# Rescheduling of the MoE expert blocks inside the scan-step groups, with the first block's row transpose and the initial expert loads moved into the preceding group

A Trainium2 kernel in raw Bass, reviewed for correctness before it was run.

## The reference

~~~python
import numpy as np
import jax
import jax.numpy as jnp
def _softmax(x, axis=-1):
    return jax.nn.softmax(x, axis=axis)
def _gelu(x):
    return jax.nn.gelu(x, approximate=True)
def _silu(x):
    return jax.nn.silu(x)
def _sigmoid(x):
    return jax.nn.sigmoid(x)
def _layernorm(x, axis=-1, eps=1e-05):
    m = jnp.mean(x, axis=axis, keepdims=True)
    v = jnp.var(x, axis=axis, keepdims=True)
    return (x - m) / jnp.sqrt(v + eps)
def _scatter_add(tgt, idx, src, axis=0):
    return tgt.at[idx].add(src)
def _segment_sum(src, seg, n):
    return jax.ops.segment_sum(src, seg, n)
kernel_name = 'mk_prb_d1_jaxref_r4_14a4fa'
def setup_inputs(seed: int=0):
    np.random.seed(seed)
    _w = jnp.asarray
    def _L0_attn_setup():
        import math
        import jax, jax.numpy as jnp
        import numpy as np
        D_MODEL = 256
        D_STATE = 16
        D_CONV = 4
        EXPAND = 2
        D_INNER = D_MODEL * EXPAND
        B_SZ = 2
        L_SEQ = 512
        DT_MIN = 0.001
        DT_MAX = 0.1
        def _silu(v):
            return v * jax.nn.sigmoid(v)
        def _mamba(x, in_proj_w, conv_w, conv_b, x_proj_w, dt_proj_w, dt_proj_b, A_log, D, out_proj_w):
            xz = jnp.einsum('bld,ed->ble', x, in_proj_w)
            x_in, z = jnp.split(xz, 2, axis=-1)
            xc = jnp.swapaxes(x_in, 1, 2)
            xc = jax.lax.conv_general_dilated(xc, conv_w, window_strides=(1,), padding=[(D_CONV - 1, 0)], dimension_numbers=('NCH', 'OIH', 'NCH'), feature_group_count=D_INNER)
            xc = xc + conv_b[None, :, None]
            x_in = _silu(jnp.swapaxes(xc, 1, 2))
            dbc = jnp.einsum('bld,ed->ble', x_in, x_proj_w)
            delta_in = dbc[..., :D_INNER]
            Bp = dbc[..., D_INNER:D_INNER + D_STATE]
            Cp = dbc[..., D_INNER + D_STATE:]
            delta = jax.nn.softplus(jnp.einsum('bld,ed->ble', delta_in, dt_proj_w) + dt_proj_b)
            A = -jnp.exp(A_log)
            def step(h, inp):
                dt, bt, ct, xt = inp
                dA = jnp.exp(dt[:, :, None] * A[None])
                h = dA * h + dt[:, :, None] * bt[:, None, :] * xt[:, :, None]
                y = jnp.einsum('bds,bs->bd', h, ct) + D * xt
                return (h, y)
            tm = lambda a: jnp.swapaxes(a, 0, 1)
            h0 = jnp.zeros((x.shape[0], D_INNER, D_STATE), x.dtype)
            _, y = jax.lax.scan(step, h0, (tm(delta), tm(Bp), tm(Cp), tm(x_in)))
            y = jnp.swapaxes(y, 0, 1)
            return jnp.einsum('ble,de->bld', y * _silu(z), out_proj_w)
        key = jax.random.key(seed)
        ks = jax.random.split(key, 8)
        def lin(k, out_f, in_f):
            return jax.random.normal(k, (out_f, in_f), jnp.float32) / np.sqrt(in_f)
        x = jax.random.normal(ks[0], (B_SZ, L_SEQ, D_MODEL), jnp.float32)
        in_proj_w = lin(ks[1], 2 * D_INNER, D_MODEL)
        conv_w = jax.random.normal(ks[2], (D_INNER, 1, D_CONV), jnp.float32) / np.sqrt(D_CONV)
        conv_b = jnp.zeros((D_INNER,), jnp.float32)
        x_proj_w = lin(ks[3], 2 * D_STATE + D_INNER, D_INNER)
        dt_proj_w = lin(ks[4], D_INNER, D_INNER)
        dt = jnp.exp(jax.random.uniform(ks[5], (D_INNER,), jnp.float32) * (math.log(DT_MAX) - math.log(DT_MIN)) + math.log(DT_MIN))
        dt_proj_b = dt + jnp.log(-jnp.expm1(-dt))
        A_log = jnp.log(jnp.tile(jnp.arange(1, D_STATE + 1, dtype=jnp.float32), (D_INNER, 1)))
        D = jnp.ones((D_INNER,), jnp.float32)
        out_proj_w = lin(ks[6], D_MODEL, D_INNER)
        return dict(x=x, in_proj_w=in_proj_w, conv_w=conv_w, conv_b=conv_b, x_proj_w=x_proj_w, dt_proj_w=dt_proj_w, dt_proj_b=dt_proj_b, A_log=A_log, D=D, out_proj_w=out_proj_w)
    _L0_attn_in = _L0_attn_setup()
    def _L0_ffn_setup():
        import jax, jax.numpy as jnp
        import numpy as np
        TOP_K = 2
        key = jax.random.key(seed)
        k1, k2, k3, k4 = jax.random.split(key, 4)
        B, N, D, E, F = (4, 512, 256, 8, 1024)
        x = jax.random.normal(k1, (B, N, D), dtype=jnp.float32)
        gate_w = jax.random.normal(k2, (D, E), dtype=jnp.float32) * D ** (-0.5)
        w1 = jax.random.normal(k3, (E, D, F), dtype=jnp.float32) * D ** (-0.5)
        w2 = jax.random.normal(k4, (E, F, D), dtype=jnp.float32) * F ** (-0.5)
        return {'x': x, 'gate_w': gate_w, 'w1': w1, 'w2': w2}
    _L0_ffn_in = _L0_ffn_setup()
    _d = {'L0_attn_x': _L0_attn_in['x'], 'L0_attn_in_proj_w': _L0_attn_in['in_proj_w'], 'L0_attn_conv_w': _L0_attn_in['conv_w'], 'L0_attn_conv_b': _L0_attn_in['conv_b'], 'L0_attn_x_proj_w': _L0_attn_in['x_proj_w'], 'L0_attn_dt_proj_w': _L0_attn_in['dt_proj_w'], 'L0_attn_dt_proj_b': _L0_attn_in['dt_proj_b'], 'L0_attn_A_log': _L0_attn_in['A_log'], 'L0_attn_D': _L0_attn_in['D'], 'L0_attn_out_proj_w': _L0_attn_in['out_proj_w'], 'L0_ffn_gate_w': _L0_ffn_in['gate_w'], 'L0_ffn_w1': _L0_ffn_in['w1'], 'L0_ffn_w2': _L0_ffn_in['w2']}
    _x0 = _d['L0_attn_x']
    _d['L0_attn_x'] = jax.random.normal(jax.random.fold_in(jax.random.key(seed), 1), (1, 4096, 256), dtype=_x0.dtype)
    del _x0
    return _d
def reference(L0_attn_x, L0_attn_in_proj_w, L0_attn_conv_w, L0_attn_conv_b, L0_attn_x_proj_w, L0_attn_dt_proj_w, L0_attn_dt_proj_b, L0_attn_A_log, L0_attn_D, L0_attn_out_proj_w, L0_ffn_gate_w, L0_ffn_w1, L0_ffn_w2):
    def _L0_attn_ref(x, in_proj_w, conv_w, conv_b, x_proj_w, dt_proj_w, dt_proj_b, A_log, D, out_proj_w):
        import math
        import jax, jax.numpy as jnp
        import numpy as np
        D_MODEL = 256
        D_STATE = 16
        D_CONV = 4
        EXPAND = 2
        D_INNER = D_MODEL * EXPAND
        B_SZ = 2
        L_SEQ = 512
        DT_MIN = 0.001
        DT_MAX = 0.1
        def _silu(v):
            return v * jax.nn.sigmoid(v)
        def _mamba(x, in_proj_w, conv_w, conv_b, x_proj_w, dt_proj_w, dt_proj_b, A_log, D, out_proj_w):
            xz = jnp.einsum('bld,ed->ble', x, in_proj_w)
            x_in, z = jnp.split(xz, 2, axis=-1)
            xc = jnp.swapaxes(x_in, 1, 2)
            xc = jax.lax.conv_general_dilated(xc, conv_w, window_strides=(1,), padding=[(D_CONV - 1, 0)], dimension_numbers=('NCH', 'OIH', 'NCH'), feature_group_count=D_INNER)
            xc = xc + conv_b[None, :, None]
            x_in = _silu(jnp.swapaxes(xc, 1, 2))
            dbc = jnp.einsum('bld,ed->ble', x_in, x_proj_w)
            delta_in = dbc[..., :D_INNER]
            Bp = dbc[..., D_INNER:D_INNER + D_STATE]
            Cp = dbc[..., D_INNER + D_STATE:]
            delta = jax.nn.softplus(jnp.einsum('bld,ed->ble', delta_in, dt_proj_w) + dt_proj_b)
            A = -jnp.exp(A_log)
            def step(h, inp):
                dt, bt, ct, xt = inp
                dA = jnp.exp(dt[:, :, None] * A[None])
                h = dA * h + dt[:, :, None] * bt[:, None, :] * xt[:, :, None]
                y = jnp.einsum('bds,bs->bd', h, ct) + D * xt
                return (h, y)
            tm = lambda a: jnp.swapaxes(a, 0, 1)
            h0 = jnp.zeros((x.shape[0], D_INNER, D_STATE), x.dtype)
            _, y = jax.lax.scan(step, h0, (tm(delta), tm(Bp), tm(Cp), tm(x_in)))
            y = jnp.swapaxes(y, 0, 1)
            return jnp.einsum('ble,de->bld', y * _silu(z), out_proj_w)
        return _mamba(x, in_proj_w, conv_w, conv_b, x_proj_w, dt_proj_w, dt_proj_b, A_log, D, out_proj_w)
    def _L0_ffn_ref(x, gate_w, w1, w2):
        import jax, jax.numpy as jnp
        import numpy as np
        TOP_K = 2
        E = gate_w.shape[-1]
        gate_logits = jnp.einsum('bnd,de->bne', x, gate_w)
        gate_probs = jax.nn.softmax(gate_logits, axis=-1)
        top_k_probs, top_k_idx = jax.lax.top_k(gate_probs, TOP_K)
        top_k_weights = top_k_probs / jnp.sum(top_k_probs, axis=-1, keepdims=True)
        comb = jnp.sum(jax.nn.one_hot(top_k_idx, E, dtype=x.dtype) * top_k_weights[..., None], axis=2)
        h = jax.nn.gelu(jnp.einsum('bnd,edf->benf', x, w1))
        expert_out = jnp.einsum('benf,efd->bend', h, w2)
        output = jnp.einsum('bne,bend->bnd', comb, expert_out)
        return output
    x = L0_attn_x
    xn = _layernorm(x, axis=-1)
    x = x + _L0_attn_ref(xn, L0_attn_in_proj_w, L0_attn_conv_w, L0_attn_conv_b, L0_attn_x_proj_w, L0_attn_dt_proj_w, L0_attn_dt_proj_b, L0_attn_A_log, L0_attn_D, L0_attn_out_proj_w) + _L0_ffn_ref(xn, L0_ffn_gate_w, L0_ffn_w1, L0_ffn_w2)
    return x
_drawn_inputs = setup_inputs
def setup_inputs(seed=0):
    import zlib
    import numpy as np
    out = dict(_drawn_inputs(seed))
    spreads = {'L0_attn_conv_b': (0.0, 0.1), 'L0_attn_D': (1.0, 0.2)}
    factors = {}
    for name, (base, spread) in spreads.items():
        noise = np.random.default_rng([zlib.crc32(name.encode()), seed]).standard_normal(out[name].shape)
        drawn = base * np.exp(spread * noise) if base else spread * noise
        out[name] = jnp.asarray(drawn.astype(out[name].dtype))
    for name, factor in factors.items():
        out[name] = (out[name] * factor).astype(out[name].dtype)
    return out
~~~

## The kernel before

This version passed the check below.

Parts that the change does not touch are left out, as marked.

~~~python
from contextlib import ExitStack
import numpy as np
import concourse.bass as bass
from concourse import mybir
ALU = mybir.AluOpType
ACT = mybir.ActivationFunctionType
F32 = mybir.dt.float32
F32R = mybir.dt.float32r
I32 = mybir.dt.int32
AX_X = mybir.AxisListType.X
P = 128
L = 4096
D = 256
KD = D // P
DI = 512
CT = DI // P
S = 16
TAPS = 4
T = 256
NCH = L // T
TT = T // P
NT = L // P
SQ = 4
NQ = S // SQ
STEPS = CT * NQ
E = 8
F = 1024
FT = F // P
HF = F // 2
SLOTS = 72
GROUPS = NCH // 2
GS = 2 * STEPS
GM = SLOTS // (GROUPS - 2)
BLOCK_AT = [m * GS // GM for m in range(GM - 1)] + [GS - 4]
FOLD_FROM = GS - 4
AHEAD = 2
EPS = 1e-5
SP_CUT = 30.0
PJ_X, PJ_OUT, PJ_Z, PJ_DT, PJ_BC, PJ_SPREAD = 8, 10, 11, 13, 15, 16
PJ_HEAD = 15
def pj_index(J, r):
    if isinstance(J, int) and J == 0 and r < PJ_OUT:
        return PJ_HEAD + r
    if isinstance(J, int) and J >= NCH - 1 and r == PJ_OUT:
        return PJ_HEAD - 1 + 24 * (NCH - 1) + PJ_X + J - (NCH - 1)
    return PJ_HEAD - 1 + 24 * J + r
def pj_ahead(J, r):
    if isinstance(J, int) and J == 0:
        return {PJ_X: 0, PJ_X + 1: 1, PJ_Z: 2, PJ_Z + 1: 3, PJ_DT: 4, PJ_DT + 1: 5, PJ_BC: 6}.get(r, r - PJ_SPREAD + 7)
    return pj_index(J - 1, r)
def spread_use(J, q, i):
    if q < 2:
# ... lines 53 to 58 left out
def mamba_moe_kernel(nc, x, in_wT, conv_w, conv_b, xp_w, bc_wT, dt_wT, dt_b, A_log, D_skip, out_wT,
                     gate_w, w1, w2, out):
    with ExitStack() as ctx:
        def sb(name, shape, dt=F32):
            return ctx.enter_context(nc.sbuf_tensor(name, shape, dt))
        def sem(name):
            return ctx.enter_context(nc.semaphore(name))
        xnT_d = nc.dram_tensor("xnT_d", [NCH, P, KD * T], F32, kind="Internal").ap()
        rows_d = nc.dram_tensor("rows_d", [(SLOTS + 8) * P, D], F32, kind="Internal").ap()
        yrows_d = nc.dram_tensor("yrows_d", [SLOTS * P, D], F32, kind="Internal").ap()
        mix_d = nc.dram_tensor("mix_d", [L, D], F32, kind="Internal").ap()
        w2s = sb("w2s", [P, E * FT * D])
        w1s = sb("w1s", [P, 3, KD, HF])
        w_in = sb("w_in", [P, KD, 2 * DI])
        w_dt = sb("w_dt", [P, CT, DI])
        w_bc = sb("w_bc", [P, CT, P])
# ... lines 75 to 81 left out
        dskip = sb("dskip", [P, CT])
        gw = sb("gw", [P, KD, E])
        bc = sb("bc", [P, 2, S, T])
        xnT = sb("xnT", [P, KD, T])
        xres = sb("xres", [P, TT, D])
        xraw = sb("xraw", [P, CT, TAPS - 1 + T])
# ... lines 88 to 124 left out
        hs = ctx.enter_context(nc.psum_tensor("hs", [P, 2, SQ * T], F32))
        ysum = ctx.enter_context(nc.psum_tensor("ysum", [P, 512], F32))
        pj = ctx.enter_context(nc.psum_tensor("pj", [P, 512], F32))
        m0 = ctx.enter_context(nc.psum_tensor("m0", [P, 512], F32))
        m1 = ctx.enter_context(nc.psum_tensor("m1", [P, 512], F32))
# ... lines 130 to 166 left out
        N_W = 12
        N_CONST = 6
        block = ctx.enter_context(nc.Block())
        @block.sync
        def _(sp):
            for i in range(8):
                nc.sync.dma_start(xn_all[:, 4 * i:4 * i + 4, :], x_t[:, 4 * i:4 * i + 4, :]).then_inc(x_load[i], 16)
            sp.wait_ge(w_load, 16 * N_W)
            for J in range(NCH):
                sp.wait_ge(head_Tcopy, J + 1)
                nc.sync.dma_start(xnT_d[J], xnT_all[:, J].rearrange("p k t -> p (k t)")).then_inc(head_Tstore, 16)
            sp.wait_ge(zero_ready, 1)
            zview = rows_d.rearrange("(b p r) d -> b p (r d)", p=P, r=8)
            for b in range(SLOTS // 8 + 1):
                nc.sync.dma_start(zview[b], zeros).then_inc(zero_stored, 16)
            sp.wait_ge(head_Tstore, 16 * NCH)
            def load_xnT(J):
                nc.sync.dma_start(xnT[:].rearrange("p k t -> p (k t)"),
                                  xnT_d[bass.ds(J, 1), :, :].rearrange("o p n -> (o p) n")).then_inc(xnT_in, 16)
            def expert_of(slot):
                return sp.value_load(slot_e[0:1, bass.ds(slot, 1)], min_val=0, max_val=E - 1)
            def load_w1(e, hf, ring):
                nc.sync.dma_start(w1s[:, ring].rearrange("p k f -> p (k f)"),
                                  w1[bass.ds(2 * e + hf, 1), :, :].rearrange("o p n -> (o p) n")).then_inc(w1_in[ring], 16)
            def load_rows(slot, ring):
                nc.sync.dma_start(xs[:, ring, :], rows_t[bass.ds(slot, 1), :, :].rearrange("o p d -> (o p) d")
                                  ).then_inc(xs_in[ring], 16)
            def load_w2(e):
                nc.sync.dma_start(w2s[:, e * FT * D:(e + 1) * FT * D], w2[e]).then_inc(w2_load, 16)
            def load_mix(n):
                b = n % 4
                sp.wait_ge(mix_out, 16 * (n // TT + 1))
                if n == 0:
                    for r in range(3):
                        sp.wait_ge(w1_in[r], 16 * (2 * SLOTS // 3 + 1))
                    sp.wait_ge(h_full, 2 * SLOTS + 2)
                wait(sp, fin_out[b], 16 * (n // 4))
                nc.sync.dma_start(fin[:, 3 * b, :], mix_t[:, n, :]).then_inc(mix_in[b], 16)
            def store_out(n):
                sp.wait_ge(fin_ready, n + 1)
                nc.sync.dma_start(out_t[:, n, :], fin[:, 3 * (n % 4), :]).then_inc(fin_out[n % 4], 16)
            load_xnT(1)
            sp.wait_ge(gate_done, NT)
            for e in range(E // 2):
                load_w2(e)
            def body(g, first=False, last=False):
                blocks = not (first or last)
                for kk in range(GS):
                    ci, k = kk // STEPS, kk % STEPS
                    J = 2 * g + ci
                    if k == 8 and not last:
                        sp.wait_ge(pj_full, pj_index(J, PJ_Z + 1) + 1)
                        load_xnT(J + 2)
                    if k == 7:
                        if not (first and ci == 0):
                            sp.wait_ge(pj_free, pj_index(J, PJ_OUT) + 1)
                            nc.sync.dma_start(mix_t[:, bass.ds(TT * (J - 1), TT), :], xres[:]).then_inc(mix_out, 16)
                    if k == 10:
                        wait(sp, mix_out, 16 * J)
                        nc.sync.dma_start(xres[:], x_t[:, bass.ds(TT * J, TT), :]).then_inc(xres_in, 16)
                    if blocks:
                        for m in range(GM):
                            block_loads(g, kk, m)
                        for m in range(GM):
                            store_block(g, kk, m)
                        for m in range(GM):
                            block_rows(g, kk, m)
                    if last:
                        if kk >= 4:
                            store_out(kk - 4)
                        if kk < NT - TT:
                            load_mix(kk)
            def block_loads(g, kk, m):
                slot = GM * (g - 1) + m
                if kk == BLOCK_AT[m] + 1:
                    e, e_next = expert_of(slot + 1), expert_of(slot + 2)
                    sp.wait_ge(h_full, 2 * slot + 3)
                    load_w1(e, 1, (2 * m + 3) % 3)
                    sp.wait_ge(h_full, 2 * slot + 4)
                    load_w1(e_next, 0, (2 * m + 4) % 3)
            def block_rows(g, kk, m):
                slot = GM * (g - 1) + m
                if kk == BLOCK_AT[m] + 1:
                    sp.wait_ge(ys_out[(m + 2) % 3], 16 * (4 * (g - 1) + (m + 2) // 3 + 1))
                    load_rows(slot + 2, (m + 2) % 3)
            def store_block(g, kk, m):
                slot = GM * (g - 1) + m
                if kk == BLOCK_AT[m] + 3:
                    sp.wait_ge(y_ready, slot + 2)
                    nc.sync.dma_start(yrows_t[bass.ds(slot, 1), :, :].rearrange("o p d -> (o p) d"),
                                      xs[:, m % 3, :]).then_inc(ys_out[m % 3], 16)
            body(0, first=True)
            sp.wait_ge(route_ready, 1)
            e = expert_of(0)
            load_w1(e, 0, 0)
            load_w1(e, 1, 1)
            load_w1(expert_of(1), 0, 2)
            sp.wait_ge(scattered, 16 * 2 * NT)
            load_rows(0, 0)
            load_rows(1, 1)
            for r in range(3):
                sp.sem_inc(ys_out[r], 16)
            for e in range(E // 2, E):
                load_w2(e)
            with sp.Fori(1, GROUPS - 1) as g:
                body(g)
            body(GROUPS - 1, last=True)
            sp.wait_ge(pj_free, pj_index(NCH, PJ_OUT) + 1)
            nc.sync.dma_start(mix_t[:, TT * (NCH - 1):TT * NCH, :], xres[:]).then_inc(mix_out, 16)
            for n in range(NT - TT, NT):
                load_mix(n)
            for n in range(NT - 4, NT):
                store_out(n)
            for b in range(4):
                sp.wait_ge(fin_out[b], 16 * NT // 4)
            for r in range(AHEAD):
                sp.wait_ge(xs_in[r], 16 * (SLOTS // 3 + 1))
        @block.gpsimd
        def _(pool):
            nc.gpsimd.memset(zeros, 0.0).then_inc(zero_ready, 1)
            nc.gpsimd.memset(ident[:], 0.0)
            nc.gpsimd.memset(half[:, 0, 0:2 * P], 0.0)
# ... lines 289 to 302 left out
            def scatter(n, c):
                nc.gpsimd.indirect_dma_start(
                    out=rows_d, out_offset=bass.IndirectOffsetOnAxis(ap=pos[:, c, n:n + 1], axis=0),
                    in_=xn_all[:, n, :], in_offset=None).then_inc(scattered, 16)
            def gather(n):
                b = n % 4
# ... lines 309 to 313 left out
            def make_u(g, kk):
                ci, k = kk // STEPS, kk % STEPS
                J, c, q = 2 * g + ci, k // NQ, k % NQ
                K = GS * g + kk
# ... lines 318 to 326 left out
            def halve(g, kk):
                K = GS * g + kk
# ... lines 329 to 333 left out
            def gate(g, ci, c):
                J = 2 * g + ci
# ... lines 336 to 338 left out
                nc.gpsimd.tensor_tensor(gz[:, ci % 2, c, :], xin[:, ci % 2, c, :], gz[:, ci % 2, c, :],
                                        ALU.mult).then_inc(gated, 1)
            def body(g, first=False, last=False):
                for kk in range(GS):
                    if not (last and kk == GS - 1):
# ... lines 344 to 352 left out
                    if first and kk >= 4:
                        if kk == 4:
                            pool.wait_ge(route_ready, 1)
                            pool.wait_ge(zero_stored, 16 * (SLOTS // 8 + 1))
                        for i in range(3 * (kk - 4), min(3 * (kk - 3), 2 * NT)):
# ... lines 358 to 372 left out
        def _(act):
# ... lines 374 to 394 left out
            def copy_wm(jt):
                act.wait_ge(wm_full, jt + 1)
                nc.scalar.activation(w_dt[:, jt, :], (m0, m1)[jt % 2][:], ACT.Copy).then_inc(wm_free, 1)
            def copy_x(J, pair):
                act.wait_ge(pj_full, pj_ahead(J, PJ_X + pair) + 1)
# ... lines 400 to 429 left out
            def decay(g, kk):
                ci, k = kk // STEPS, kk % STEPS
                J, c, q = 2 * g + ci, k // NQ, k % NQ
                if k == 0:
                    act.wait_ge(delta_ready, J + 1)
                wait(act, mul_done, GS * g + kk - 1)
                for s in range(SQ):
                    ins = nc.scalar.activation(hs[:, kk % 2, s * T:(s + 1) * T], delta[:, ci, c, :], ACT.Exp,
# ... lines 438 to 455 left out
            softplus(0, 0)
            spread_copy(0, 0, True)
            spread_copy(0, 1, True)
            act.wait_ge(a_ready, 1)
            decay(0, 0)
            def body(g, first=False, last=False):
                for kk in range(GS):
                    ci, k = kk // STEPS, kk % STEPS
                    J = 2 * g + ci
                    if not (last and kk == GS - 1):
                        decay(g if kk < GS - 1 else g + 1, (kk + 1) % GS)
                    if first and kk == 2:
                        act.wait_ge(gap_ready, 1)
                        nc.scalar.activation(small[3], small[3], ACT.Exp).then_inc(gap_exp, 1)
                    prep = not (last and ci == 1)
                    if k < 2:
                        spread_copy(J, 2 + k, first and ci == 0)
                    if prep:
                        if k == 2 or k == 3:
                            copy_x(J + 1, k - 2)
                        if k == 6 or k == 7:
                            copy_z(J + 1, 1 - ci, k - 6)
                        if k == 7:
                            silus(J + 1, 1 - ci)
                        if k == 11:
                            softplus(J + 1, 1 - ci)
                        if k >= 14:
                            spread_copy(J + 1, k - 14)
                    for m in range(GM):
                        if not (first or last) and kk == BLOCK_AT[m] + 1:
                            slot = GM * (g - 1) + m
                            act.wait_ge(y_full, slot + 1)
                            for hf in range(2):
                                act.wait_ge(h_full, 2 * slot + hf + 3)
                                nc.scalar.activation(
                                    hT[:, 4 * hf:4 * hf + 4, :].rearrange("p f n -> p (f n)"),
                                    (m1, m0)[hf][:], ACT.Gelu_apprx_tanh).then_inc(h_act, 1)
                            nc.scalar.preload_act_table_set("natural_log_exp_and_others")
            act.sem_inc(h_act, 2)
            body(0, first=True)
            with act.Fori(1, GROUPS - 1) as g:
                body(g)
            body(GROUPS - 1, last=True)
        @block.vector
        def _(dve):
            nc.vector.memset(xraw[:, :, 0:TAPS - 1], 0.0).then_inc(halo_ready, 1)
            dve.wait_ge(const_ready, N_CONST)
            nc.vector.tensor_copy(pick[:], pickf).then_inc(pick_ready, 1)
            nc.vector.tensor_copy(em8, em8i)
            nc.vector.tensor_copy(slotf, sloti)
            for n in range(NT + 2):
                if n < NT:
                    if n % 4 == 0:
                        dve.wait_ge(x_load[n // 4], 16)
# ... lines 510 to 514 left out
            def then(ins):
                count[0] += 1
                ins.then_inc(rt, 1)
                dve.wait_ge(rt, count[0])
            dve.wait_ge(mean_done, NT)
            nc.vector.tensor_scalar(small[0], mv[:, :, 1], EPS, None, ALU.add).then_inc(var_ready, 1)
            dve.wait_ge(root_ready, 1)
# ... lines 522 to 525 left out
            then(nc.vector.tensor_tensor(rstd, small[2], small[3], ALU.mult))
            with dve.Fori(0, NT // 4) as i:
                for j in range(4):
                    row = xn_all[:, bass.ds(4 * i + j, 1), :].rearrange("p o d -> p (o d)")
# ... lines 530 to 532 left out
            def v(i):
                return w1s_flat[:, D * i:D * i + NT * E].rearrange("p (n e) -> p n e", e=E)
            lg = m1[:, 0:NT * E].rearrange("p (n e) -> p n e", e=E)
            shape = [P, NT, E]
            em8_b = em8.unsqueeze(1).broadcast_to(shape)
            def over_e(a):
                return a.unsqueeze(2).broadcast_to(shape)
            best, pick1, second, pick2 = small[0], v(2), small[1], v(4)
            def choose():
                dve.wait_ge(zero_stored, 16 * (SLOTS // 8 + 1))
                dve.wait_ge(gate_done, NT)
                then(nc.vector.tensor_reduce(best, lg, AX_X, ALU.max))
                then(nc.vector.tensor_tensor(v(0), lg, over_e(best), ALU.is_equal))
# ... lines 546 to 556 left out
            def place():
# ... lines 558 to 584 left out
                nc.vector.memset(slot_e[:, SLOTS:], 0)
                nc.vector.tensor_scalar(slot_e[:, 0:SLOTS], ends_sum, float(E - 1), None, ALU.min
                                        ).then_inc(route_ready, 1)
            def conv(J, par, c, first=False):
                if c % 2 == 0:
# ... lines 590 to 609 left out
            def cut(J, ci):
                dve.wait_ge(pj_free, pj_ahead(J, PJ_DT + 1) + 1)
                nc.vector.tensor_scalar(xc[:, ci], delta[:, ci], SP_CUT, None, ALU.min).then_inc(sp_min, 1)
            def split_bc(J):
                dve.wait_ge(pj_full, pj_ahead(J, PJ_BC) + 1)
# ... lines 615 to 621 left out
                nc.vector.tensor_tensor(delta[:, ci], delta[:, ci], xc[:, ci], ALU.max).then_inc(delta_ready, 1)
                dve.wait_ge(delta_ready, J + 1)
                nc.vector.tensor_tensor(dx[:, ci], delta[:, ci], xin[:, ci], ALU.mult).then_inc(dx_ready, 1)
            def skip_term(g, ci, c):
                J = 2 * g + ci
                dve.wait_ge(sum_done, STEPS * J + NQ * c + NQ)
                nc.vector.scalar_tensor_tensor(out=xin[:, ci % 2, c, :], in0=xin[:, ci % 2, c, :], scalar=dskip[:, c:c + 1],
                                               in1=ysum[:, 0:T], op0=ALU.mult, op1=ALU.add).then_inc(y_skip, 1)
            def add_experts(n):
                b = n % 4
                acc = fin[:, 3 * b, :]
                dve.wait_ge(mix_in[b], 16 * (n // 4 + 1))
                dve.wait_ge(pick_in[b], 32 * (n // 4 + 1))
                nc.vector.scalar_tensor_tensor(out=acc, in0=fin[:, 3 * b + 1, :], scalar=wgt[:, 0, n:n + 1], in1=acc,
                                               op0=ALU.mult, op1=ALU.add).then_inc(fin_half, 1)
                dve.wait_ge(fin_half, n + 1)
                nc.vector.scalar_tensor_tensor(out=acc, in0=fin[:, 3 * b + 2, :], scalar=wgt[:, 1, n:n + 1], in1=acc,
                                               op0=ALU.mult, op1=ALU.add).then_inc(fin_ready, 1)
            def add_x(J):
                dve.wait_ge(pj_full, pj_index(J + 1, PJ_OUT) + 1)
                dve.wait_ge(xres_in, 16 * (J + 1))
                ins = nc.vector.tensor_tensor(xres[:].rearrange("p n d -> p (n d)"), pj[:],
                                              xres[:].rearrange("p n d -> p (n d)"), ALU.add)
                ins.then_inc(pj_free, 1)
            for c in range(CT):
                conv(0, 0, c, c == 0)
            dve.wait_ge(a_exp, 1)
            nc.vector.tensor_scalar(a_neg[:], a_neg[:], -1.0, None, ALU.mult).then_inc(a_ready, 1)
            copy_delta(0, 0, 0)
            copy_delta(0, 0, 1)
            cut(0, 0)
            split_bc(0)
            finish_delta(0, 0)
            def body(g, first=False, last=False):
                blocks = not (first or last)
                for kk in range(GS):
                    ci, k = kk // STEPS, kk % STEPS
                    J, c, q = 2 * g + ci, k // NQ, k % NQ
                    K = GS * g + kk
                    prep = not (last and ci == 1)
                    dve.wait_ge(exp_done, K + 1)
                    dve.wait_ge(u_done, K + 1)
                    at_zero = first and ci == 0
                    if not at_zero:
                        dve.wait_ge(carry_saved, K - STEPS + 1)
                    for s in range(SQ):
# ... lines 668 to 670 left out
                    ins.then_inc(scan_done, 1)
                    if (first or last) and kk % 4 == 1 and not (first and kk == 1):
                        skip_term(g, (kk - 5) // STEPS, (kk // 4 - 1) % CT)
                    if blocks and kk % 4 == 3:
                        skip_term(g, (kk - 7) // STEPS, (kk // 4 - 1) % CT)
                    dve.wait_ge(scan_done, K + 1)
                    nc.vector.tensor_copy(carry[:, c, SQ * q:SQ * q + SQ],
                                          hs[:, kk % 2, :].rearrange("p (s t) -> p s t", s=SQ)[:, :, T - 1]
                                          ).then_inc(carry_saved, 1)
                    if c == 0:
                        dve.wait_ge(pj_free, spread_use(J, q, 3) + 1)
                    if blocks or (first and kk - 2 >= FOLD_FROM) or (last and kk < 2):
                        dve.wait_ge(half_done, K - 1 - FOLD_FROM)
                    else:
                        wait(dve, sum_done, K - 1)
                    nc.vector.tensor_tensor(prod[:, kk % 2, :], hs[:, kk % 2, :],
                                            bc[:, 1, SQ * q:SQ * q + SQ, :].rearrange("p s t -> p (s t)"),
                                            ALU.mult).then_inc(mul_done, 1)
                    if first and kk == 1:
                        choose()
                    if first and kk == 2:
                        place()
                    for m in range(GM):
                        if blocks and kk == BLOCK_AT[m]:
                            slot = GM * (g - 1) + m
                            dve.wait_ge(xsT_full, slot + 1)
                            dve.wait_ge(h_full, 2 * slot + 2)
                            nc.vector.tensor_copy(xsT[:].rearrange("p k n -> p (k n)"), m1[:, 0:KD * P]
                                                  ).then_inc(xsT_ready, 1)
                    if k == 5 and not at_zero:
                        add_x(J - 1)
                    if prep:
                        if 3 <= k < 3 + CT:
                            conv(J + 1, 1 - ci, k - 3)
                        if k == 8 or k == 10:
                            copy_delta(J + 1, 1 - ci, 0 if k == 8 else 1)
                        if k == 10:
                            cut(J + 1, 1 - ci)
                        if k == 11:
                            split_bc(J + 1)
                        if k == 13:
                            finish_delta(J + 1, 1 - ci)
                    if last and kk >= 3:
                        add_experts(kk - 3)
                    for m in range(GM):
                        if blocks and kk == BLOCK_AT[m] + 3:
                            slot = GM * (g - 1) + m
                            dve.wait_ge(y_full, slot + 2)
                            nc.vector.tensor_copy(xs[:, m % 3, :], m0[:, 0:D]).then_inc(y_ready, 1)
            dve.sem_inc(y_ready, 1)
            body(0, first=True)
            with dve.Fori(1, GROUPS - 1) as g:
                body(g)
            body(GROUPS - 1, last=True)
            skip_term(GROUPS - 1, 1, CT - 1)
            add_x(NCH - 1)
            for n in range(GS - 3, NT):
                add_experts(n)
        @block.tensor
        def _(pe):
            def head_transpose(J):
                wait(pe, head_Tcopy, J - 3)
                for tt in range(TT):
                    pe.wait_ge(xn_ready, TT * J + tt + 1)
                    for kd in range(KD):
                        ins = nc.tensor.transpose(hs_bank(J)[:, kd * T + tt * P:kd * T + tt * P + P],
                                                  xn_all[:, TT * J + tt, kd * P:kd * P + P], ident[:])
                ins.then_inc(head_T, 1)
            def merge(jt):
                wait(pe, wm_free, jt - 1)
                for it in range(CT):
                    ins = nc.tensor.matmul((m0, m1)[jt % 2][:], xw_tmp[:, it, P * jt:P * jt + P], dtw_tmp[:, it, :],
                                           start=(it == 0), stop=(it == CT - 1))
                ins.then_inc(wm_full, 1)
            def logits(n):
                if n == 0:
                    pe.wait_ge(head_Tcopy, NCH)
                    pe.wait_ge(wm_free, CT)
                for kd in range(KD):
                    ins = nc.tensor.matmul(m1[:, E * n:E * n + E], xnT_all[:, n // TT, kd, P * (n % TT):P * (n % TT) + P],
                                           gw[:, kd, :], start=(kd == 0), stop=(kd == KD - 1))
                ins.then_inc(gate_done, 1)
            def prefixes():
                pe.wait_ge(mask_ready, 1)
                mask = w1s_flat[:, 5 * D:5 * D + NT * E]
                nc.tensor.matmul(m0[:, 0:256], upper, mask, start=True, stop=True)
                nc.tensor.matmul(m0[:, 256:512], ones, mask, start=True, stop=True).then_inc(prefix_ready, 1)
            def in_proj(J, r, m):
                wait(pe, pj_free, pj_ahead(J, r))
# ... lines 760 to 764 left out
                for j in range(2):
                    for kd in range(KD):
                        ins = nc.tensor.matmul(pj[:, T * j:T * j + T], w_in[:, kd, P * (m + j):P * (m + j + 1)],
                                               rows[:, kd, :], start=(kd == 0), stop=(kd == KD - 1))
                ins.then_inc(pj_full, 1)
            def delta_proj(J, ci, pair):
# ... lines 771 to 785 left out
            def spread(J, q, i):
                wait(pe, pj_free, spread_use(J, q, i))
                for j in range(2):
                    row = S * (i // 2) + SQ * q + 2 * (i % 2) + j
                    ins = nc.tensor.matmul(pj[:, T * j:T * j + T], pick[:, row:row + 1].broadcast_to([P, P]), bcr[:],
                                           start=True, stop=True)
                ins.then_inc(pj_full, 1)
            def out_proj(J, ci):
# ... lines 794 to 800 left out
            def sum_states(g, kk, folded):
                K = GS * g + kk
# ... lines 803 to 814 left out
                ins.then_inc(sum_done, 1)
            def block_T(g, m):
                slot = GM * (g - 1) + m
                pe.wait_ge(xs_in[m % 3], 16 * (4 * (g - 1) + m // 3 + 1))
                pe.wait_ge(h_act, 2 * slot + 1)
                for kd in range(KD):
                    ins = nc.tensor.transpose(m1[:, P * kd:P * kd + P], xs[:, m % 3, P * kd:P * kd + P], ident[:])
                ins.then_inc(xsT_full, 1)
            def block_h(g, m, i):
                slot = GM * (g - 1) + m
                hf = i // 2
                if i == 0:
                    pe.wait_ge(xsT_ready, slot + 1)
                if i == 2:
                    pe.wait_ge(y_ready, slot + 1)
                hi = 2 * m + hf
                if i % 2 == 0:
                    pe.wait_ge(w1_in[hi % 3], 16 * (8 * (g - 1) + hi // 3 + 1))
                for f in (2 * (i % 2), 2 * (i % 2) + 1):
                    for kd in range(KD):
                        ins = nc.tensor.matmul((m1, m0)[hf][:, P * f:P * f + P], w1s[:, hi % 3, kd, P * f:P * f + P],
                                               xsT[:, kd, :], start=(kd == 0), stop=(kd == KD - 1))
                if i % 2 == 1:
                    ins.then_inc(h_full, 1)
            def block_y(g, m, i, e):
                slot = GM * (g - 1) + m
                if i == 0:
                    pe.wait_ge(h_act, 2 * slot + 4)
                for f in (2 * i, 2 * i + 1):
                    ins = nc.tensor.matmul(m0[:, 0:D], hT[:, f, :], w2s[:, bass.ds(e * (FT * D) + f * D, D)],
                                           start=(f == 0), stop=(f == FT - 1))
                if i == 3:
                    ins.then_inc(y_full, 1)
            def block_quarter(g, kk, i, e):
                for m in range(GM):
                    if kk == BLOCK_AT[m] + 1:
                        block_h(g, m, i)
                    if kk == BLOCK_AT[m] + 2:
                        block_y(g, m, i, e)
            pe.wait_ge(const_ready, N_CONST)
            pe.wait_ge(w_first, 32)
            head_transpose(0)
            pe.wait_ge(head_Tcopy, 1)
            in_proj(0, PJ_X, 0)
            head_transpose(1)
            head_transpose(2)
            in_proj(0, PJ_X + 1, 2)
            head_transpose(3)
            head_transpose(4)
            in_proj(0, PJ_Z, 4)
            pe.wait_ge(w_load, 16 * N_W)
            for jt in range(CT):
                merge(jt)
            in_proj(0, PJ_Z + 1, 6)
            for J in range(5, NCH):
                head_transpose(J)
# ... lines 871 to 875 left out
                logits(n)
            bc_proj(0, 0)
            pe.wait_ge(pick_ready, 1)
            for i in range(8):
                for n in range(8 + 3 * i, 11 + 3 * i):
                    logits(n)
                if i == 0:
                    pe.wait_ge(pj_free, pj_ahead(0, PJ_BC) + 1)
                spread(0, i // 4, i % 4)
            def body(g, first=False, last=False):
                blocks = not (first or last)
                for kk in range(GS):
                    ci, k = kk // STEPS, kk % STEPS
                    J = 2 * g + ci
                    prep = not (last and ci == 1)
                    e = None
                    if blocks:
                        for m in range(GM):
                            if kk == BLOCK_AT[m] + 2:
                                e = pe.value_load(slot_e[0:1, bass.ds(GM * (g - 1) + m, 1)], min_val=0, max_val=E - 1)
                    if first and kk == 2:
                        prefixes()
                    if blocks:
                        for m in range(GM):
                            if kk == BLOCK_AT[m]:
                                block_T(g, m)
                    if prep and (k == 2 or k == 3):
                        in_proj(J + 1, PJ_X + k - 2, 2 * (k - 2))
                    if k == 5 and not (first and ci == 0):
                        out_proj(J - 1, 1 - ci)
                    if prep:
                        if k == 6:
                            in_proj(J + 1, PJ_Z, 4)
                        if k == 7:
                            in_proj(J + 1, PJ_Z + 1, 6)
                        if k == 8 or k == 10:
                            delta_proj(J + 1, 1 - ci, 0 if k == 8 else 1)
                        if k == 11:
                            bc_proj(J + 1, 1 - ci)
                    for i in range(4):
                        if k < 2:
                            spread(J, 2 + k, i)
                        if prep and k >= 14:
                            spread(J + 1, k - 14, i)
                        if blocks:
                            block_quarter(g, kk, i, e)
                    if blocks:
                        if kk < 3:
                            sum_states(g - 1, kk - 3 + GS, True)
                        else:
                            sum_states(g, kk - 3, True)
                    if first:
                        if 1 <= kk <= FOLD_FROM:
                            sum_states(g, kk - 1, False)
                        if kk - 3 >= FOLD_FROM:
                            sum_states(g, kk - 3, True)
                    if last:
                        if kk == 0:
                            sum_states(g - 1, GS - 3, True)
                            sum_states(g - 1, GS - 2, True)
                        if kk == 1:
                            sum_states(g - 1, GS - 1, True)
                        if kk >= 1:
                            sum_states(g, kk - 1, False)
            pe.sem_inc(h_full, 2)
            pe.sem_inc(y_full, 1)
            body(0, first=True)
            pe.wait_ge(w2_load, 16 * E)
            with pe.Fori(1, GROUPS - 1) as g:
                body(g)
            body(GROUPS - 1, last=True)
            sum_states(GROUPS - 1, GS - 1, False)
            out_proj(NCH - 1, 1)
_INS = {
    "x": (L, D), "in_wT": (D, 2 * DI), "conv_w": (DI, 1, TAPS), "conv_b": (DI,), "xp_w": (DI, DI),
    "bc_wT": (DI, 2 * S), "dt_wT": (DI, DI), "dt_b": (DI,), "A_log": (DI, S), "D_skip": (DI,),
    "out_wT": (DI, D), "gate_w": (D, E), "w1": (2 * E, P, KD * HF), "w2": (E, P, FT * D),
}
def kernel(L0_attn_x, L0_attn_in_proj_w, L0_attn_conv_w, L0_attn_conv_b, L0_attn_x_proj_w, L0_attn_dt_proj_w,
           L0_attn_dt_proj_b, L0_attn_A_log, L0_attn_D, L0_attn_out_proj_w, L0_ffn_gate_w, L0_ffn_w1, L0_ffn_w2):
    import concourse.bacc as bacc
    from concourse.bass_utils import run_bass_kernel_spmd
    w1 = np.asarray(L0_ffn_w1).reshape(E, KD, P, 2, HF).transpose(0, 3, 2, 1, 4).reshape(2 * E, P, KD * HF)
    w2 = np.asarray(L0_ffn_w2).reshape(E, FT, P, D).transpose(0, 2, 1, 3).reshape(E, P, FT * D)
    xp = np.asarray(L0_attn_x_proj_w)
# ... lines 961 to 968 left out
    aps = [nc.dram_tensor(k, shape, F32, kind="ExternalInput").ap() for k, shape in _INS.items()]
    out = nc.dram_tensor("out", (L, D), F32, kind="ExternalOutput").ap()
# ... lines 971 to 974 left out
~~~

## The change

The twelve expert blocks of each group move to a hand-picked table, `H_AT`, that repeats the same pattern of steps in both chunks of the group. Each block runs its hidden matmuls and gelu at its listed step, its row transpose one step earlier and its output matmuls one step later. The transpose for a group's first block is issued at the last step of the group before, so the pipeline stays full over the loop's back edge. The sync engine therefore issues the first expert weights and rows inside the first group's body.

~~~diff
--- before.py
+++ after.py
@@ -30,9 +30,9 @@
 SLOTS = 72
 GROUPS = NCH // 2
 GS = 2 * STEPS
 GM = SLOTS // (GROUPS - 2)
-BLOCK_AT = [m * GS // GM for m in range(GM - 1)] + [GS - 4]
+H_AT = [0, 2, 6, 10, 12, 14, 16, 18, 22, 26, 28, 30]
 FOLD_FROM = GS - 4
 AHEAD = 2
 EPS = 1e-5
 SP_CUT = 30.0
@@ -230,45 +230,46 @@
                         for m in range(GM):
                             store_block(g, kk, m)
                         for m in range(GM):
                             block_rows(g, kk, m)
+                    if first and kk == GS - 2:
+                        sp.wait_ge(route_ready, 1)
+                        e = expert_of(0)
+                        load_w1(e, 0, 0)
+                        load_w1(e, 1, 1)
+                        load_w1(expert_of(1), 0, 2)
+                        sp.wait_ge(scattered, 16 * 2 * NT)
+                        load_rows(0, 0)
+                        load_rows(1, 1)
+                        for e in range(E // 2, E):
+                            load_w2(e)
                     if last:
                         if kk >= 4:
                             store_out(kk - 4)
                         if kk < NT - TT:
                             load_mix(kk)
             def block_loads(g, kk, m):
                 slot = GM * (g - 1) + m
-                if kk == BLOCK_AT[m] + 1:
+                if kk == H_AT[m]:
                     e, e_next = expert_of(slot + 1), expert_of(slot + 2)
                     sp.wait_ge(h_full, 2 * slot + 3)
                     load_w1(e, 1, (2 * m + 3) % 3)
                     sp.wait_ge(h_full, 2 * slot + 4)
                     load_w1(e_next, 0, (2 * m + 4) % 3)
             def block_rows(g, kk, m):
                 slot = GM * (g - 1) + m
-                if kk == BLOCK_AT[m] + 1:
+                if kk == H_AT[m]:
                     sp.wait_ge(ys_out[(m + 2) % 3], 16 * (4 * (g - 1) + (m + 2) // 3 + 1))
                     load_rows(slot + 2, (m + 2) % 3)
             def store_block(g, kk, m):
                 slot = GM * (g - 1) + m
-                if kk == BLOCK_AT[m] + 3:
+                if kk == min(H_AT[m] + 2, GS - 1):
                     sp.wait_ge(y_ready, slot + 2)
                     nc.sync.dma_start(yrows_t[bass.ds(slot, 1), :, :].rearrange("o p d -> (o p) d"),
                                       xs[:, m % 3, :]).then_inc(ys_out[m % 3], 16)
-            body(0, first=True)
-            sp.wait_ge(route_ready, 1)
-            e = expert_of(0)
-            load_w1(e, 0, 0)
-            load_w1(e, 1, 1)
-            load_w1(expert_of(1), 0, 2)
-            sp.wait_ge(scattered, 16 * 2 * NT)
-            load_rows(0, 0)
-            load_rows(1, 1)
             for r in range(3):
                 sp.sem_inc(ys_out[r], 16)
-            for e in range(E // 2, E):
-                load_w2(e)
+            body(0, first=True)
             with sp.Fori(1, GROUPS - 1) as g:
                 body(g)
             body(GROUPS - 1, last=True)
             sp.wait_ge(pj_free, pj_index(NCH, PJ_OUT) + 1)
@@ -481,9 +482,9 @@
                             softplus(J + 1, 1 - ci)
                         if k >= 14:
                             spread_copy(J + 1, k - 14)
                     for m in range(GM):
-                        if not (first or last) and kk == BLOCK_AT[m] + 1:
+                        if not (first or last) and kk == H_AT[m]:
                             slot = GM * (g - 1) + m
                             act.wait_ge(y_full, slot + 1)
                             for hf in range(2):
                                 act.wait_ge(h_full, 2 * slot + hf + 3)
@@ -636,8 +637,12 @@
                                                op0=ALU.mult, op1=ALU.add).then_inc(fin_half, 1)
                 dve.wait_ge(fin_half, n + 1)
                 nc.vector.scalar_tensor_tensor(out=acc, in0=fin[:, 3 * b + 2, :], scalar=wgt[:, 1, n:n + 1], in1=acc,
                                                op0=ALU.mult, op1=ALU.add).then_inc(fin_ready, 1)
+            def copy_xsT(slot):
+                dve.wait_ge(xsT_full, slot + 1)
+                dve.wait_ge(h_full, 2 * slot + 2)
+                nc.vector.tensor_copy(xsT[:].rearrange("p k n -> p (k n)"), m1[:, 0:KD * P]).then_inc(xsT_ready, 1)
             def add_x(J):
                 dve.wait_ge(pj_full, pj_index(J + 1, PJ_OUT) + 1)
                 dve.wait_ge(xres_in, 16 * (J + 1))
                 ins = nc.vector.tensor_tensor(xres[:].rearrange("p n d -> p (n d)"), pj[:],
@@ -689,15 +694,12 @@
                     if first and kk == 1:
                         choose()
                     if first and kk == 2:
                         place()
-                    for m in range(GM):
-                        if blocks and kk == BLOCK_AT[m]:
-                            slot = GM * (g - 1) + m
-                            dve.wait_ge(xsT_full, slot + 1)
-                            dve.wait_ge(h_full, 2 * slot + 2)
-                            nc.vector.tensor_copy(xsT[:].rearrange("p k n -> p (k n)"), m1[:, 0:KD * P]
-                                                  ).then_inc(xsT_ready, 1)
+                    if blocks and kk + 1 in H_AT:
+                        copy_xsT(GM * (g - 1) + H_AT.index(kk + 1))
+                    if kk == GS - 1 and not last:
+                        copy_xsT(GM * g)
                     if k == 5 and not at_zero:
                         add_x(J - 1)
                     if prep:
                         if 3 <= k < 3 + CT:
@@ -712,9 +714,9 @@
                             finish_delta(J + 1, 1 - ci)
                     if last and kk >= 3:
                         add_experts(kk - 3)
                     for m in range(GM):
-                        if blocks and kk == BLOCK_AT[m] + 3:
+                        if blocks and kk == min(H_AT[m] + 2, GS - 1):
                             slot = GM * (g - 1) + m
                             dve.wait_ge(y_full, slot + 2)
                             nc.vector.tensor_copy(xs[:, m % 3, :], m0[:, 0:D]).then_inc(y_ready, 1)
             dve.sem_inc(y_ready, 1)
@@ -846,11 +848,11 @@
                 if i == 3:
                     ins.then_inc(y_full, 1)
             def block_quarter(g, kk, i, e):
                 for m in range(GM):
-                    if kk == BLOCK_AT[m] + 1:
+                    if kk == H_AT[m]:
                         block_h(g, m, i)
-                    if kk == BLOCK_AT[m] + 2:
+                    if kk == H_AT[m] + 1:
                         block_y(g, m, i, e)
             pe.wait_ge(const_ready, N_CONST)
             pe.wait_ge(w_first, 32)
             head_transpose(0)
@@ -890,16 +892,18 @@
                     prep = not (last and ci == 1)
                     e = None
                     if blocks:
                         for m in range(GM):
-                            if kk == BLOCK_AT[m] + 2:
+                            if kk == H_AT[m] + 1:
                                 e = pe.value_load(slot_e[0:1, bass.ds(GM * (g - 1) + m, 1)], min_val=0, max_val=E - 1)
                     if first and kk == 2:
                         prefixes()
                     if blocks:
-                        for m in range(GM):
-                            if kk == BLOCK_AT[m]:
+                        for m in range(1, GM):
+                            if kk == H_AT[m] - 1:
                                 block_T(g, m)
+                    if kk == GS - 1 and not last:
+                        block_T(g + 1, 0)
                     if prep and (k == 2 or k == 3):
                         in_proj(J + 1, PJ_X + k - 2, 2 * (k - 2))
                     if k == 5 and not (first and ci == 0):
                         out_proj(J - 1, 1 - ci)
~~~

## The check

The check is the build for the chip, then a run in the instruction-level simulator with its race detector on. The run must end, and the outputs must be finite and agree with the reference within bounds. The ways it can end:

A. it passes
B. a data race: two accesses to the same memory (SBUF, PSUM or DRAM) that nothing orders, a PSUM bank conflict among them
C. a semaphore race: a wait that different increments can meet, or an increment or clear that is not ordered with a wait and can change what the wait sees
D. deadlock or hang: instructions wait on each other for ever, whether the build finds the cycle, the simulator stops, or the run times out
E. NaN or inf turns up in an output or on the way
F. wrong values: finite, but they differ from the reference by more than the check allows
G. a read of memory that was never written or still holds another tile's data, or an access out of bounds
H. the build refuses the kernel: no space, an operand or instruction that the hardware rules do not allow, or a check of the builder such as low-precision accumulation
I. the chip stops the program with an error

## The review, before the run

`GM` is 12 and `GS` is 32. For block m, T runs at H-1, h and gelu at H, y at H+1, and the y copy and store at min(H+2, 31). The smallest gap in `H_AT` is 2, and the wrap from 30 to 32 is also 2. This gives the same overlap as the old table: T(m+1) shares a step with y(m), and h(m+1) with the copy of y(m).

**Least trusted: the group boundary, steps 30, 31 and 0.**
- PE step 30 runs h(11). Its third quarter waits on `y_ready` from the copy of y(10), which DVE does at step 30. DVE step 30 needs only the exp that ACT issued at step 29, so this closes.
- PE step 31 first runs `block_T(g + 1, 0)`. It waits for `h_act >= 2*slot+1`, the first gelu of block 11 on ACT step 30. Then y(11) runs between the spreads.
- DVE step 31 runs `copy_xsT(GM * g)` before the y(11) copy, the same order as on PE. The y(11) spreads need ACT's step 31, whose `decay(g+1, 0)` needs products only through step 30. There is no cycle.
- PE step 0 runs h(0), which needs `xsT_ready` and `y_ready` from DVE step 31.

**Row ring.**
- T(g+1, 0) waits for `xs_in[0] >= 16*(4g+1)`. Ring 0 receives one initial load, then four per group from m = 1, 4, 7, 10.
- The m=10 load is issued at SP step 28 and waits for block 9's store. That store is issued in the same step, and `store_block` precedes `block_rows`.
- At step 30, the m=11 load likewise follows block 10's store.

**Extra trip in group 6.** T runs for slot 72.
- `xs_in[0]` reaches 16*25, as needed.
- `h_act` reaches 2+144=146 against 145.
- `h_full` reaches 146 against 146.
- `xsT_full` reaches 73 against 73.
- Slot 72 lies in the zeroed part of `rows_d`, so the read is finite, and its `xsT` is never consumed.

**First group.**
- SP has no work after step 26 there, so the block moved to step 30 keeps its place in SP's stream. Its waits on `route_ready` and `scattered` are kept.
- The scatters end at pool step 25 (64 at three a step from 4), before PE's step 31 needs the rows.
- The seeds of `h_act`, `h_full`, `y_full` and `y_ready` all precede `body(0)`.
- `sem_inc(ys_out[r], 16)` moves earlier but still comes before every store and every SP wait on it.
- T(1,0) overwrites the logits in `m1`. DVE's reads precede `route_ready`, SP waits on that, and PE waits on the resulting `xs_in`.

**PSUM banks.** The Trainium skill's PSUM page asks for ordering by bank and quadrant.
- `m1` goes T, DVE copy, h, gelu, next T. The links are `xsT_full`, `xsT_ready`, `h_full` and `h_act`.
- `m0` goes h, gelu, y, DVE copy, next h. The links are `h_full`, `h_act >= 2*slot+4`, `y_full` and `y_ready`.
- Accumulation chains in these banks never interleave with another start flag in the same bank. The spreads write `pj`.

**SBUF reuse.**
- `xsT` is rewritten only after `h_full >= 2*slot+2`.
- `hT` is rewritten after `y_full >= slot+1`.
- A `w1s` ring is reloaded after the half that used it; `w1_in` ends at 49 per ring, which `load_mix` expects.

**Other steps where DVE or ACT feeds `pj`.**
- At 5, 8, 10 and 11, `out_proj`, `delta_proj` and `bc_proj` precede the block quarters on PE. DVE's `add_x` at step 5 sits behind `copy_xsT(2)`, which needs only T(2), issued before `out_proj`.
- At 0, 14, 16 and 30, h is interleaved with spreads. ACT copies the spreads before its gelu, and DVE at that step needs only earlier copies.
- - Sum and fold steps: DVE at kk needs folds through kk-2, hence sums finished by PE at kk-1 if `half` is a ring of two.

**Indices and numerics.** `H_AT.index(kk + 1)` covers m=1..11 exactly once, and m=0 comes from step 31. The expert register `e` is loaded at each y step. Arithmetic is unchanged. The remaining doubt is the hidden pool and setup lines, which the change does not touch.

A 0.87, B 0.03, C 0.02, D 0.05, E 0.005, F 0.01, G 0.005, H 0.005, I 0.005.

Forecast: A

## The result

The version passed the check.

## Why

The change moves when blocks run. The semaphore handshakes between engines keep their form, so the pass rests on counts still matching and on no engine waiting for something placed behind its own wait.

**The group boundary.** Block 11 has H = 30, so its output matmuls run on PE in step 31.
- `min(H_AT[m] + 2, GS - 1)` puts the DVE copy and the SP store in step 31 too. Without the clamp both would fall on step 32 and never be emitted. The next group's `block_h` at `i == 2` would then wait on `y_ready` for ever.
- In PE's step 31, `block_T(g + 1, 0)` comes first, then spreads alternate with the quarters of y(11), then the sum. The transpose waits for the first gelu of block 11, which ACT runs in step 30.
- The spreads need ACT's step 31. Its `decay` waits for products only through step 30 and for the `delta_ready` that DVE raises in step 29, so DVE may already sit in step 31 waiting on `y_full`.

**The transpose ahead of the loop.** `block_T(1, 0)` now runs in `body(0)`, before PE's step-31 spreads. It needs `h_act >= 1`, and `act.sem_inc(h_act, 2)` stands before ACT's `body(0)`. With that seed after the body, ACT would stop in step 31 at spread copies whose spreads PE issues only after the transpose, and both would hang. The seed of `h_full`, which DVE's `copy_xsT(0)` needs, also precedes PE's `body(0)`.

**The initial loads.** SP has nothing else to do after step 26 of the first group. Placing them at step 30 therefore leaves their order as it was, with the `route_ready` and `scattered` waits kept. The `sem_inc` on `ys_out` moves earlier, still ahead of every SP wait on it.

**Two blocks two steps apart.** At steps such as 28 and 30, SP stores block m-1 and then loads rows whose wait counts that store. This works because `store_block` is called before `block_rows`. The reverse order would make SP wait for a DMA it had not issued. On PE, the second half of h(m) waits for DVE's copy of y(m-1) in the same step number. DVE's waits on PE there are for earlier steps, or for work that PE issues ahead of that wait.

**The extra transpose.** The loop runs g = 1 to 6, and its last trip transposes slot 72.
- `xs_in[0]` gets one initial load and four per trip, 25 in all, which is what the transpose asks.
- `h_act` ends at 146 against 145, `h_full` at 146 against 146, and `xsT_full` at 73 against 73.
- The rows lie in the zeroed tail of `rows_d`, and no hidden matmul uses the resulting `xsT`.

**Banks and buffers.**
- `m1` passes from transpose to DVE copy to hidden matmul to gelu through `xsT_full`, `xsT_ready`, `h_full` and `h_act`.
- `m0` passes through `h_full`, `h_act`, `y_full` and `y_ready`.
- No two entries of `H_AT` are adjacent, so h and y never share a step and no start flag lands inside the open y accumulation in `m0`.
- `xsT` is rewritten only after `dve.wait_ge(h_full, 2 * slot + 2)`, when every earlier hidden matmul has read it.
- Each `w1s` ring is reloaded only after the half that used it.

**Not settled.** The bodies of `spread_copy`, `halve` and `sum_states` are left out above, so the claims about their waits are partly inferred. No timing is shown, so whether the new table is faster is open. The slips named here were not run.

## On a chip

A simulator pass leaves open whether gelu, exp and the other activations stay within the bounds on silicon. Bank collisions in `m0` and `m1` look closed on a chip as well, because the code orders each hand-over of these banks by semaphore. No chip run is shown.

## The review in hindsight

The forecast was right. The step that decided it was the trace of steps 30, 31 and 0. It saw that PE's transpose comes before the spreads and y(11), and that ACT's `decay(g+1, 0)` "needs products only through step 30". The row-ring check added that "`store_block` precedes `block_rows`". The totals for slot 72 closed the other likely fault, a wait one increment short after the last trip.

Two closings were looser than they read. "DVE step 30 needs only the exp that ACT issued at step 29" leaves out the waits on `u_done`, `carry_saved` and `half_done` in the same step. The half wait is taken up later, the `u_done` wait is not. The ring of two for `half` is an assumption: the shape of `half` is not among the printed lines; only an indexed use of it is. Neither gap changed the outcome.

## What to carry to other kernels

When a pipeline stage is moved across a loop's back edge, recount the seed increments, the first trip and the surplus last trip with numbers, and check that each seed stands before the first wait that now uses it. When stages are packed closer together, list for each engine the order of calls inside one step, because a producer and its waiter may now share that step. Where an offset from a table can run past the last step, check that every entry still emits its work exactly once. For PSUM, follow each bank through all its owners, as the Trainium skill's PSUM page asks for ordering by bank and quadrant.
